# A change to a kernel

A Trainium2 kernel in raw Bass. Each change is traced through the code before it is run; then its result is given, and at the end why.

## The inputs

From the reference program:

~~~python
kernel_name = 'mk_conv_attn_hybrid_d2_conv_nhwc256_r2_70dcaf'
~~~

The reference program's inputs, by name, type and shape:

~~~text
x: float32 [32, 32, 32, 128]
L0_conv_Wq: float32 [128, 128]
L0_conv_bq: float32 [128]
L0_conv_Wk: float32 [128, 128]
L0_conv_bk: float32 [128]
L0_conv_Wv: float32 [128, 128]
L0_conv_bv: float32 [128]
L0_conv_Wo: float32 [128, 128]
L0_conv_bo: float32 [128]
L0_conv_logit_scale: float32 [8, 1, 1]
L0_conv_cpb_w1: float32 [256, 2]
L0_conv_cpb_b1: float32 [256]
L0_conv_cpb_w2: float32 [8, 256]
L1_attn_Wqkv: float32 [128, 384]
L1_attn_Wproj: float32 [128, 128]
L1_attn_bproj: float32 [128]
L1_ffn_gate_w: float32 [128, 8]
L1_ffn_gate_b: float32 [8]
L1_ffn_W1: float32 [8, 128, 256]
L1_ffn_b1: float32 [8, 256]
L1_ffn_W2: float32 [8, 256, 128]
L1_ffn_b2: float32 [8, 128]
~~~

## The kernel

This version passes the check below. Parts that the changes do not touch are left out, as marked.

~~~python
from contextlib import ExitStack
import concourse.bass as bass
import numpy as np
from concourse import mybir
P = 128
IMAGES, SIDE, D = 32, 32, 128
TOKENS = SIDE * SIDE
TILES = TOKENS // P
ROWS = P // SIDE
HALF = TOKENS // 2
WS, SHIFT = 8, 4
WTOK = WS * WS
WINDOWS = TOKENS // WTOK
HA, DA = 8, 16
PAIRS = HA // 2
HB, DB = 4, 32
RADIUS = 32
E, HID = 8, 256
CH = HID // P
GROUP = 4
GATE_N, GATE_STRIDE = 96, 56
REL = 2 * WS - 1
GATE_PARTS = 3
# ... lines 24 to 26 left out
ALU = mybir.AluOpType
ACT = mybir.ActivationFunctionType
AX_X = mybir.AxisListType.X
EXP_LN_SET = "natural_log_exp_and_others"
GELU_SET = "gelu_and_others"
NORM_SHIFT = 20
LN2 = float(np.log(2.0))
NORM_CAP = 1e12
MASKED = -1e30
CONST = {}
def _columns():
    at = 0
    for name, width in (("identity", P), ("group_mean", P), ("head_ones", P), ("head_mask_a", HA), ("head_mask_b", HB),
                        ("tri", E * E), ("mask_a", 4 * WTOK), ("mask_b", P), ("ones_a", DB), ("ones_b", DB)):
        CONST[name] = (at, at + width)
        at += width
    return at
CONST_WIDTH = _columns()
def shape_constants():
    c = np.zeros((P, CONST_WIDTH), np.float32)
    def put(name, value):
        a, _ = CONST[name]
        value = np.asarray(value, np.float32)
        c[:value.shape[0], a:a + value.shape[1]] = value
# ... lines 51 to 59 left out
    put("tri", np.broadcast_to((e[None] < e[:, None]).reshape(1, -1), (P, E * E)))
    img = np.zeros((SIDE, SIDE), np.int32)
    cuts = (slice(0, -WS), slice(-WS, -SHIFT), slice(-SHIFT, None))
    for a, hs in enumerate(cuts):
        for b, ws in enumerate(cuts):
            img[hs, ws] = 3 * a + b
    win = img.reshape(SIDE // WS, WS, SIDE // WS, WS).transpose(0, 2, 1, 3).reshape(SIDE // WS, SIDE // WS, WTOK)
    for bottom in range(2):
        for right in range(2):
# ... lines 69 to 71 left out
            c[:, a:a + WTOK] = m
    n = SIDE * (ch // SIDE) + (ch % SIDE + SHIFT) % SIDE
    d = n[:, None] - n[None]
    put("mask_b", np.where((d >= 0) & (d <= RADIUS), 0.0, MASKED))
    r = np.arange(-(WS - 1), WS, dtype=np.float32)
    tbl = np.stack(np.meshgrid(r, r, indexing="ij"), axis=-1) / (WS - 1) * 8.0
    tbl = (np.sign(tbl) * np.log2(np.abs(tbl) + 1.0) / np.log2(8.0)).reshape(-1, 2)
    table = tbl[::-1].T.astype(np.float32)
    q = ch % WTOK
    unfold = np.stack([(np.arange(WS)[:, None] == WS - 1 - q[None] % WS) & (WS - 1 - q[None] // WS == py)
                       for py in range(WS)], axis=1).astype(np.float32).reshape(WS, WS * P)
    return c, table, unfold
def expert_selectors():
    s = np.zeros((GATE_PARTS * E, E, P), np.float32)
    for e in range(E):
        s[e::E, e] = 1.0
    return s.reshape(GATE_PARTS * E, E * P)
def count(image, per, k):
    if isinstance(image, int):
        image, k = (image, k) if 0 <= image < IMAGES else ((0, 0) if image < 0 else (IMAGES, 0))
        v = image * per + k
        return v if v > 0 else None
    return image * per + k
def hybrid_kernel(nc, x, wq, bq, wk, bk, wv, bv, wo, bo, logit_scale, cpb_w1, cpb_b1, cpb_w2,
                  w_qkv, w_proj, b_proj, gate_w, gate_b, w1, b1, w2, b2, consts, rel_table, unfold, selectors, out):
    scratch = nc.dram_tensor("rel_bias_scratch", [HA, REL * REL], F32)
    x_rolled = x.rearrange("a (t r) c d -> a r c t d", r=ROWS)
    out_rolled = out.rearrange("a (t r) c d -> a r c t d", r=ROWS)
    col_pieces = (((0, SIDE - SHIFT), (SHIFT, SIDE)), ((SIDE - SHIFT, SIDE), (0, SHIFT)))
    IO_DMAS = ROWS * len(col_pieces)
    with ExitStack() as ctx:
        def sb(name, shape, dt=F32):
            return ctx.enter_context(nc.sbuf_tensor(name, shape, dt))
        def bank(name):
            return ctx.enter_context(nc.psum_tensor(name, [P, HALF], F32))
        def sem(name):
            return ctx.enter_context(nc.semaphore(name))
        k = sb("k_consts", [P, CONST_WIDTH])
        def const(name, rows=P):
            a, b = CONST[name]
            return k[0:rows, a:b]
        ident = const("identity")
        sel = sb("expert_sel", [GATE_PARTS * E, E * P], BF16)
        ident16 = sb("ident16", [P, P], BF16)
        head_ones = sb("head_ones", [P, P], F32R)
        wq_s, wk_s, wv_s, wo_s = (sb(n, [P, P]) for n in ("wq_s", "wk_s", "wv_s", "wo_s"))
        wqkv_s = sb("wqkv_s", [P, 3 * P])
        wp_s = sb("wp_s", [P, P])
        gw_s = sb("gw_s", [P, GATE_N])
        w1_h = sb("w1_h", [P, E * HID], F32R)
        w1_l = sb("w1_l", [P, E * HID], F32R)
        w2_h = sb("w2_h", [P, E * CH * P], F32R)
        w2_l = sb("w2_l", [P, E * CH * P], F32R)
        b1_s = sb("b1_s", [P, E * CH])
        b2_s = sb("b2_s", [GATE_PARTS * E, P])
        b2_p = sb("b2_p", [GATE_PARTS * E, GATE_PARTS, P], BF16)
        b2_r = sb("b2_r", [GATE_PARTS * E, 2, P])
        cols = sb("cols", [P, 8])
        row_a = sb("row_a", [P, P])
        row_b = sb("row_b", [P, P])
# ... lines 132 to 154 left out
        rs_b = sb("rs_b", [P, 3, TILES])
        xt_b = sb("xt_b", [P, TOKENS])
        q_b = sb("q_b", [P, TOKENS])
        k_b = sb("k_b", [P, TOKENS])
        km_b = sb("km_b", [P, 2, HB, P])
        v_b = sb("v_b", [P, TOKENS])
        ot_b = sb("ot_b", [P, TOKENS])
        t2 = sb("t2", [P, TILES, D])
        st_c = sb("st_c", [P, TILES, 6])
        mv_c = sb("mv_c", [P, TILES, 2])
        rs_c = sb("rs_c", [P, 3, TILES])
        xn_c = sb("xn_c", [P, TILES, D])
        xh_c = sb("xh_c", [P, TOKENS], F32R)
        xl_c = sb("xl_c", [P, TOKENS], F32R)
        lg = sb("lg", [P, TILES, E])
        pr = sb("pr", [P, TILES, E])
        col_c = sb("col_c", [P, 3, TILES])
        rank_c = sb("rank_c", [P, TILES, E])
        cw = sb("cw", [P, 3, TILES, E])
        cw3 = sb("cw3", [P, TILES, GATE_PARTS, E], BF16)
        cwt = sb("cwt", [GATE_PARTS * E, TOKENS], BF16)
        hid = sb("hid", [P, 8, HALF])
        hid_h = sb("hid_h", [P, 8, HALF], F32R)
        hid_l = sb("hid_l", [P, 4, HALF], F32R)
        xt_c = hid[:, 0:2, :].rearrange("p a n -> p (a n)")
        xn_b = hid[:, 2:4, :].rearrange("p a (t d) -> p (a t) d", d=D)
        cmp_c = [hid[:, 4 + n, :].rearrange("p (t e f) -> p t e f", t=TILES, e=E) for n in range(2)]
        sq_h, sq_l = [hid_h[:, n, :] for n in range(4)], [hid_l[:, n, :] for n in range(4)]
        y_s = sb("y_s", [P, HALF])
        hid_s = hid[:, 0:2, 0:REL * REL]
        rel_s = hid[0:HA, 2, 0:REL * REL]
        tab_s = hid[0:2, 3, 0:REL * REL]
        unf_s = hid[0:WS, 4:6, :].rearrange("p a n -> p (a n)")[:, 0:HA * REL * WS].rearrange("p (y w) -> p y w", w=WS)
        fold_s = hid[0:WS, 6:8, :].rearrange("p a n -> p (a n)")
        s_sb = [sb("s_sb_a", [P, HA, WTOK]), sb("s_sb_b", [P, HB, P])]
        mx_s = [sb("mx_a", [P, HA]), sb("mx_b", [P, HB])]
        p_sb = [sb("p_sb_a", [P, 4, P]), sb("p_sb_b", [P, 4, P])]
        pt_sb = [sb("pt_sb_a", [P, 4, P]), sb("pt_sb_b", [P, 4, P])]
        sum_inv = sb("sum_inv", [P, 2 * P])
        Z = [bank("bank_z0"), bank("bank_z1")]
        Y, W, SA, SB, T, O = (bank(n) for n in ("bank_y", "bank_w", "bank_sa", "bank_sb", "bank_t", "bank_o"))
        loaded = sem("loaded")
        setup = sem("setup")
        setup_act = sem("setup_act")
        w_split = sem("w_split")
        sq_high, sq_low = sem("sq_high"), sem("sq_low")
        xs_ready = sem("xs_ready")
        bias_io = sem("bias_io")
        ready = sem("ready")
        x_in, x_copied, res_ready = sem("x_in"), sem("x_copied"), sem("res_ready")
        gn = sem("gn")
        xt_a_ready = sem("xt_a_ready")
        qk_ready, qk_sb, sq_ready, ss_ready, ln_ready, rn_ready, qn_ready, km_ready, av_ready, av_sb = (
            sem(n) for n in ("qk_ready", "qk_sb", "sq_ready", "ss_ready", "ln_ready", "rn_ready", "qn_ready",
                             "km_ready", "av_ready", "av_sb"))
        outa_ready, outb_ready = sem("outa_ready"), sem("outb_ready")
        ln_b, ln_c = sem("ln_b"), sem("ln_c")
        t1b_ready = sem("t1b_ready")
        bqk_ready, bq_sb, bk_sb, bkm_ready, bv_ready, bv_sb = (
            sem(n) for n in ("bqk_ready", "bq_sb", "bk_sb", "bkm_ready", "bv_ready", "bv_sb"))
        gate = sem("gate")
        two = ("a", "b")
        s_ready, s_added, s_max, s_sub, p_ready, pt_ready, pt_copied, o_ready, o_norm = (
            [sem(f"{n}_{w}") for w in two] for n in ("s_ready", "s_added", "s_max", "s_sub", "p_ready", "pt_ready",
                                                     "pt_copied", "o_ready", "o_norm"))
        web_ready, z_ready, gelu_ready, hw_ready, hi_ready, lo_pool, lo_dve, y_done, y_copied, yt_ready, fin_ready, stored = (
            sem(n) for n in ("web_ready", "z_ready", "gelu_ready", "hw_ready", "hi_ready", "lo_pool", "lo_dve", "y_done", "y_copied", "yt_ready",
                             "fin_ready", "stored"))
        sum_logs, sums_inverted = sem("sum_logs"), sem("sums_inverted")
        STEPS = TILES + 1
        LN_STEPS, GN_STEPS, GATE_STEPS = 33, 18, 21
        DVE_LOW = 3
        UNITS = 4 * TILES
        def need(eng, s, image, per, kth):
            v = count(image, per, kth)
            if v is not None:
                eng.wait_ge(s, v)
        def schedule(eng, body):
            def peeled(i):
                body(i, i < IMAGES, 1 <= i <= IMAGES, i >= 2, i + 1 < IMAGES)
            for i in range(3):
                peeled(i)
            with eng.Fori(3, IMAGES - 1) as i:
                body(i, True, True, True, True)
            for i in range(IMAGES - 1, IMAGES + 2):
                peeled(i)
        def unit(t, m):
            return t // 4, 2 * (t % 4) + m // 2, m % 2
        def low_part(c, t, m):
            if m == DVE_LOW:
                return lo_dve, c, TILES, t + 1
            return lo_pool, c, 3 * TILES, 3 * t + m + 1
        block = ctx.enter_context(nc.Block())
        loads = [(k[:], consts), (tab_s, rel_table), (fold_s, unfold), (sel[:], selectors), (wq_s[:], wq), (wk_s[:], wk), (wv_s[:], wv), (wo_s[:], wo),
                 (wqkv_s[:], w_qkv), (wp_s[:], w_proj), (gw_s[:, 0:E], gate_w),
                 (w1_s.rearrange("p (e n) -> p e n", e=E), w1.rearrange("e p n -> p e n")),
                 (w2_s.rearrange("p (e c n) -> p e c n", e=E, c=CH), w2.rearrange("e (c p) n -> p e c n", p=P)), (b1_s[:], b1),
                 (cols[:, 0:1], bq), (cols[:, 1:2], bk), (cols[:, 2:3], bv), (cols[:, 3:4], logit_scale),
                 (row_b[:], b_proj.to_broadcast([P, P])), (bo_s[:], bo.to_broadcast([P, P])),
                 (gb_s[:], gate_b.to_broadcast([P, E])), (cw1_s[:], cpb_w1), (cb1_s[:], cpb_b1),
                 (cw2_s[:], cpb_w2.rearrange("(c p) n -> p c n", p=P))]
        loads += [(b2_s[E * g:E * g + E, :], b2) for g in range(GATE_PARTS)]
        @block.sync
        def _(sp):
            for dst, src in loads:
                sp.dma_start(dst, src).then_inc(loaded, 16)
            def load_image(i):
                for r in range(ROWS):
                    for (p0, p1), (c0, c1) in col_pieces:
                        sp.dma_start(xin[SIDE * r + p0:SIDE * r + p1, :, :], x_rolled[i, r, c0:c1, :, :]).then_inc(x_in, 16)
            def store_image(c):
                for r in range(ROWS):
                    for (p0, p1), (c0, c1) in col_pieces:
                        sp.dma_start(out_rolled[c, r, c0:c1, :, :], xn_c[SIDE * r + p0:SIDE * r + p1, :, :]).then_inc(stored, 16)
            load_image(0)
            sp.wait_ge(setup, 9)
            sp.dma_start(scratch.ap(), rel_s).then_inc(bias_io, 16)
            sp.wait_ge(bias_io, 16)
            unfolded = bass.AP(scratch, 0, [[1, WS], [REL, HA * REL], [1, WS]])
            sp.dma_start(unf_s, unfolded).then_inc(bias_io, 16)
            def body(i, do_a, do_b, do_c, do_next):
                a, b, c = i, i - 1, i - 2
                if not isinstance(i, int) or i >= 3:
                    need(sp, fin_ready, c - 1, 2, 2)
                    store_image(c - 1)
                if do_a:
                    need(sp, x_in, a, 16 * IO_DMAS, 16 * IO_DMAS)
                    need(sp, ln_b, b, LN_STEPS, 2)
                    sp.dma_start(x_res[:], xin[:]).then_inc(x_copied, 16)
                if do_next:
                    need(sp, xt_a_ready, a, 2, 2)
                    need(sp, x_copied, a, 16, 16)
                    load_image(i + 1)
            schedule(sp, body)
            need(sp, fin_ready, IMAGES - 1, 2, 2)
            store_image(IMAGES - 1)
            sp.wait_ge(stored, 16 * IO_DMAS * IMAGES)
        @block.tensor
        def _(pe):
            mm, tr = pe.matmul, pe.transpose
            pe.wait_ge(loaded, 16 * len(loads))
            for c in range(CH):
                last = mm(Z[c][:, 0:REL * REL], cw1_s[:, c * P:(c + 1) * P], tab_s, start=True, stop=True)
            last.then_inc(setup, 1)
            pe.wait_ge(setup, 3)
            for c in range(CH):
                last = mm(Y[0:HA, 0:REL * REL], cw2_s[:, c, :], hid_s[:, c, :], start=(c == 0), stop=(c == CH - 1))
            last.then_inc(setup, 1)
            mm(W[:, 0:P], cols[:, 2:3].to_broadcast([P, P]), wo_s[:], start=True, stop=True).then_inc(setup, 1)
            pe.wait_ge(bias_io, 32)
            for py in range(WS):
                last = mm(SA[:, :].rearrange("p (h n) -> p h n", h=HA), fold_s[:, py * P:py * P + P],
                          unf_s.rearrange("p (h y) w -> p h (y w)", h=HA)[:, :, py * WS:py * WS + WTOK],
                          start=(py == 0), stop=(py == WS - 1))
            last.then_inc(setup, 1)
            pe.wait_ge(ready, 3)
            def tokens(j):
                return slice(P * j, P * j + P)
            def rolled(t):
                return (t - SHIFT // ROWS) % TILES
            def window(w):
                return slice(WTOK * w, WTOK * w + WTOK)
            q_flat = qk_a[:, 0:2, :].rearrange("p a n -> p (a n)")
            def image_half(f, h, free):
                need(pe, x_in, f, 16 * IO_DMAS, 16 * IO_DMAS)
                free()
                for j in range(4):
                    tile = (4 * h + j + SHIFT // ROWS) % TILES
                    last = tr(T[:, P * j:P * j + P], xin[:, tile, :], ident)
                last.then_inc(xt_a_ready, 1)
            def group_stats(f, step, free):
                need(pe, gn, f, GN_STEPS, step - 1)
                free()
                if step == 6:
                    mm(O[:, 0:2], const("group_mean"), gstat[:, 12:14], start=True, stop=True).then_inc(gn, 1)
                else:
                    mm(O[:, 2:3], const("group_mean"), gstat[:, 17:18], start=True, stop=True).then_inc(gn, 1)
            def queries(f, h):
                need(pe, gn, f, GN_STEPS, GN_STEPS)
                need(pe, gelu_ready, f - 3, UNITS, UNITS)
                mm(Z[h][:, :], wq_s[:], xn_a[:, HALF * h:HALF * h + HALF], start=True, stop=True).then_inc(qk_ready, 1)
            def window_values(a, g, dst):
                need(pe, qk_sb, a, 4, g + 1)
                for j in range(4):
                    for half in range(2):
                        last = mm(dst[WTOK * half:WTOK * half + WTOK, P * j:P * j + P],
                                  xn_a[:, window(4 * g + j)], wv_s[:], start=True, stop=True)
                last.then_inc(av_ready, 1)
            def banded_values(a, b, c):
                for h, dst in enumerate((T, O)):
                    need(pe, ln_ready, a, 4, 3 + h)
                    if h == 0:
                        need(pe, pt_copied[0], b, TILES, TILES)
                        need(pe, pt_copied[1], b - 1, TILES, TILES)
                        need(pe, fin_ready, c - 1, 2, 2)
                    else:
                        need(pe, o_norm[0], b, TILES, TILES)
# ... lines 352 to 356 left out
            def squared_norms(a, n, dst):
                need(pe, sq_low, a, 4, n + 1)
                need(pe, av_sb, a, 8, 2 * n + 2)
                mm(dst[:, :], head_ones[:], sq_h[n], start=True, stop=False)
                mm(dst[:, :], head_ones[:], sq_l[n], start=False, stop=True).then_inc(ss_ready, 1)
            def banded_out(h, dst):
                for j in range(4):
                    last = mm(dst[:, P * j:P * j + P], ot_b[:, tokens(4 * h + j)], wp_s[:], start=True, stop=True)
                last.then_inc(outb_ready, 1)
            def prepare(i, do_a, do_b, do_c):
                a, b, c = i, i - 1, i - 2
                def last_y_free():
                    need(pe, pt_copied[0], b, TILES, TILES)
                    need(pe, pt_copied[1], b - 1, TILES, TILES)
                    need(pe, fin_ready, c - 1, 2, 1)
                if do_c:
                    need(pe, o_norm[1], c, TILES, TILES)
                    need(pe, hw_ready, c - 1, UNITS, UNITS)
                    banded_out(1, W)
                if 0 <= i - 3 or not isinstance(i, int):
                    transposed_y(1, c - 1, last_y_free)
                if do_c:
                    need(pe, y_copied, c - 1, 2, 2)
                    banded_out(0, Y)
                if do_b:
# ... lines 382 to 389 left out
                if do_a:
# ... lines 391 to 393 left out
                    need(pe, pt_copied[1], b - 1, TILES, TILES)
                    need(pe, fin_ready, c - 1, 2, 2)
                    need(pe, o_norm[0], b, TILES, TILES)
                    need(pe, o_norm[1], b - 1, TILES, TILES)
# ... lines 398 to 402 left out
                if do_c:
                    need(pe, ln_c, c, LN_STEPS, 29)
                    for h, dst in enumerate((Y, W)):
                        for j in range(4):
                            last = tr(dst[:, P * j:P * j + P], xn_c[:, 4 * h + j, :], ident)
                        last.then_inc(ln_c, 1)
                if do_a:
# ... lines 410 to 425 left out
                if do_b:
                    need(pe, ln_b, b, LN_STEPS, 33)
                    for n, (w0, dst) in enumerate(((0, SA), (0, SB), (P, Z[0]), (P, Z[1]))):
                        h = n % 2
                        if n >= 2:
                            need(pe, ln_ready, a, 4, n - 1)
                            need(pe, gelu_ready, c - 1, UNITS, UNITS)
                        mm(dst[:, :], wqkv_s[:, w0:w0 + P], xt_b[:, HALF * h:HALF * h + HALF],
                           start=True, stop=True).then_inc(bqk_ready, 1)
            def gate_rows(c):
                need(pe, gate, c, GATE_STEPS, 19)
                wt = W[:, :].bitcast(BF16)
                for t in range(TILES):
                    last = tr(wt[0:GATE_PARTS * E, tokens(t)], cw3[:, t, :, :].rearrange("p g e -> p (g e)"), ident16[:])
                last.then_inc(gate, 1)
            def expert_bias(c, half):
                need(pe, gate, c, GATE_STEPS, 21)
                if half == 0:
                    need(pe, xs_ready, c, 4, 4)
                else:
                    need(pe, y_copied, c, 2, 1)
                for g in range(GATE_PARTS):
                    mm(Y[:, :], b2_p[:, g, :], cwt[:, HALF * half:HALF * half + HALF], start=(g == 0), stop=False)
            def scores(t, w, a, b):
                if w == 0:
# ... lines 451 to 467 left out
            def bank_t_free(t, use, a, b, c, all_on):
                extra = {2: (gn, a + 1, GN_STEPS, 1), 3: (gn, a + 1, GN_STEPS, 2), 5: (fin_ready, c, 2, 1)}
                probs_a, probs_b = (pt_copied[0], a, TILES, t), (pt_copied[1], b, TILES, t)
                last_probs = [(pt_copied[1], b, TILES, t - 1), (pt_copied[0], a, TILES, t - 1)]
# ... lines 472 to 483 left out
            def transposed_probs(t, w, n, free):
                need(pe, p_ready[w], n, TILES, t + 1)
                free()
                for j in range(4):
                    last = tr(T[:, P * j:P * j + P], p_sb[w][:, j, :], ident)
                last.then_inc(pt_ready[w], 1)
# ... lines 490 to 517 left out
            def spread_weights(t, j, c):
                e, half = 2 * (t % 4) + j, t // 4
                if t == 0 and j == 0:
                    need(pe, gate, c, GATE_STEPS, 21)
                else:
                    need(pe, hw_ready, c, UNITS, 4 * t + 2 * j)
                mm(W[:, :], sel[:, e * P:(e + 1) * P], cwt[:, HALF * half:HALF * half + HALF],
                   start=True, stop=True).then_inc(web_ready, 1)
            def hidden(t, m, b, c):
                half, e, ch = unit(t, m)
                if 4 * t + m < 2:
                    need(pe, xs_ready, c, 4, 4)
                    need(pe, bk_sb, b, 2, 1 + m)
                    need(pe, ln_ready, b + 1, 4, 1 + m)
                else:
                    need(pe, gelu_ready, c, UNITS, 4 * t + m - 1)
                w = slice(HID * e + P * ch, HID * e + P * ch + P)
                x = slice(HALF * half, HALF * half + HALF)
                mm(Z[m % 2][:, :], w1_h[:, w], xh_c[:, x], start=True, stop=False)
                mm(Z[m % 2][:, :], w1_h[:, w], xl_c[:, x], start=False, stop=False)
                mm(Z[m % 2][:, :], w1_l[:, w], xh_c[:, x], start=False, stop=True).then_inc(z_ready, 1)
            def expert_out(t, m, c):
                half, e, ch = unit(t, m)
                if t % 4 == 0 and m == 0:
                    expert_bias(c, half)
                w, slot = slice(P * (CH * e + ch), P * (CH * e + ch) + P), 4 * (t % 2) + m
                need(pe, hi_ready, c, UNITS, 4 * t + m + 1)
                mm(Y[:, :], w2_h[:, w], hid_h[:, slot, :], start=False, stop=False)
                mm(Y[:, :], w2_l[:, w], hid_h[:, slot, :], start=False, stop=False)
                need(pe, *low_part(c, t, m))
                mm(Y[:, :], w2_h[:, w], hid_l[:, m, :], start=False, stop=(t % 4 == 3 and m == 3)).then_inc(y_done, 1)
            def transposed_y(half, c, free):
                need(pe, y_copied, c, 2, half + 1)
                free()
                for j in range(4):
                    last = tr(T[:, P * j:P * j + P], y_s[:, P * j:P * j + P], ident)
                last.then_inc(yt_ready, 1)
            for h in range(2):
                image_half(0, h, lambda: need(pe, gn, 0, GN_STEPS, h))
# ... lines 557 to 566 left out
                    def t_free(use):
                        return lambda: bank_t_free(t, use, a, b, c, all_on)
                    def o_free():
                        need(pe, o_norm[1], b, TILES, t - 1)
                        need(pe, o_norm[0], a, TILES, t - 1)
                    def stats_read():
                        if do_next and t in (5, 6):
                            need(pe, gn, a + 1, GN_STEPS, 7 if t == 5 else 11)
# ... lines 575 to 631 left out
            schedule(pe, body)
            last_c = IMAGES - 1
            transposed_y(1, last_c, lambda: need(pe, fin_ready, last_c, 2, 1))
        @block.scalar
        def _(act):
# ... lines 637 to 644 left out
            def image_copy(f, h):
                need(act, xt_a_ready, f, 2, h + 1)
                need(act, qn_ready, f - 1, 4, 4)
                func(xraw[:, HALF * h:HALF * h + HALF], T[:, :], ACT.Copy).then_inc(gn, 1)
            def group_rstd(f):
                need(act, gn, f, GN_STEPS, 11)
                func(gstat[:, 19:20], gstat[:, 18:19], ACT.Ln, bias=eps5[:, 0:1]).then_inc(gn, 1)
                need(act, gn, f, GN_STEPS, 12)
                func(gstat[:, 20:21], gstat[:, 19:20], ACT.Exp, scale=-0.5).then_inc(gn, 1)
            def layer_rstd(s, n, mv, rs):
                need(act, s, n, LN_STEPS, 18)
                func(rs[:, 0, :], mv[:, :, 1], ACT.Ln, bias=eps5[:, 0:1]).then_inc(s, 1)
                need(act, s, n, LN_STEPS, 19)
                func(rs[:, 1, :], rs[:, 0, :], ACT.Exp, scale=-0.5).then_inc(s, 1)
            def layer_copy(s, n, banks, dst):
                for h, src in enumerate(banks):
                    need(act, s, n, LN_STEPS, 31 + h)
                    func(dst[:, HALF * h:HALF * h + HALF], src[:, :], ACT.Copy).then_inc(s, 1)
            def queries_keys(f, n, src):
                need(act, s_ready[0], f - 1, TILES, TILES)
                need(act, km_ready, f - 1, TILES, TILES)
                need(act, qk_ready, f, 4, n + 1)
                func(qk_a[:, n, :], src[:, :], ACT.Identity, bias=cols[:, n // 2:n // 2 + 1]).then_inc(qk_sb, 1)
# ... lines 668 to 674 left out
            def body(i, do_a, do_b, do_c, do_next):
                a, b, c = i, i - 1, i - 2
                def window_values(g, src):
                    need(act, av_ready, a, 4, g + 1)
                    for par in range(2):
                        ps = slice(WTOK * par, WTOK * par + WTOK)
                        v = src[ps, :].rearrange("p (w j e c) -> p w j e c", w=4, j=PAIRS, e=2)
                        dst = v_a[ps, 4 * g:4 * g + 4, :].rearrange("p w (j e c) -> p w j e c", j=PAIRS, e=2)
                        func(dst[:, :, :, par, :], v[:, :, :, par, :], ACT.Copy).then_inc(av_sb, 1)
                def high_squares(n):
                    need(act, sq_ready, a, 4, n + 1)
                    need(act, y_done, c - 1, UNITS, UNITS)
                    func(sq_h[n], sq_a[:, n, :], ACT.Copy).then_inc(sq_high, 1)
                if do_a:
# ... lines 689 to 707 left out
                def log_norm(n, src):
                    need(act, ss_ready, a, 4, n + 1)
                    func(sq_a[:, n, :], src[:, :], ACT.Ln, bias=eps5[:, 1:2], scale=2.0 ** NORM_SHIFT).then_inc(ln_ready, 1)
                if do_c:
                    need(act, z_ready, c - 1, UNITS, UNITS)
                    for h in (1, 0):
                        src = (Y, W)[h]
                        func(xh_c[:, HALF * h:HALF * h + HALF], src[:, :], ACT.Copy).then_inc(xs_ready, 1)
                if do_a:
                    for n, src in enumerate((*Z, T, O)):
                        log_norm(n, src)
                if do_c:
                    need(act, gate, c, GATE_STEPS, 4)
                    func(pr[:, :, :], lg[:, :, :], ACT.Exp).then_inc(gate, 1)
                if do_a:
                    for n in (2, 0, 3, 1):
                        need(act, ln_ready, a, 4, n + 1)
                        func(sq_a[:, n, :], sq_a[:, n, :], ACT.Exp, scale=-0.5,
                             bias=eps5[:, 2 + n // 2:3 + n // 2]).then_inc(rn_ready, 1)
                if do_c:
                    act.preload_act_table_set(GELU_SET)
                if do_b:
                    need(act, bkm_ready, b - 1, TILES, TILES)
                    for h in range(2):
                        need(act, bqk_ready, b, 4, 3 + h)
                        func(k_b[:, HALF * h:HALF * h + HALF], Z[h][:, :], ACT.Copy).then_inc(bk_sb, 1)
                    need(act, s_ready[1], b - 1, TILES, TILES)
                    for h, src in enumerate((SA, SB)):
                        need(act, bqk_ready, b, 4, 1 + h)
                        func(q_b[:, HALF * h:HALF * h + HALF], src[:, :], ACT.Copy).then_inc(bq_sb, 1)
                for t in range(STEPS):
                    now, before = t < TILES, t > 0
                    def gelu(m):
                        _, e, ch = unit(t, m)
                        need(act, z_ready, c, UNITS, 4 * t + m + 1)
                        if t >= 2:
                            need(act, *low_part(c, t - 2, m))
                        else:
                            need(act, *low_part(c - 1, TILES - 2 + t, m))
                        func(hid[:, 4 * (t % 2) + m, :], Z[m % 2][:, :], ACT.Gelu,
                             bias=b1_s[:, CH * e + ch:CH * e + ch + 1]).then_inc(gelu_ready, 1)
                    def probs_copy(w, n):
                        need(act, pt_ready[w], n, TILES, t)
                        if t >= 2:
                            need(act, o_ready[w], n, TILES, t - 1)
                        else:
                            need(act, o_ready[w], n - 1, TILES, TILES)
                        func(pt_sb[w][:, :, :].rearrange("p j n -> p (j n)"), T[:, :], ACT.Copy).then_inc(pt_copied[w], 1)
                    def probs(w, n):
                        need(act, s_sub[w], n, TILES, t + 1)
                        need(act, pt_ready[w], n, TILES, t)
                        func(p_sb[w][:, :, :].rearrange("p j n -> p (j n)"), s_sb[w][:, :, :].rearrange("p h n -> p (h n)"),
                             ACT.Exp, scale=1.0 if w == 0 else float(DB) ** -0.5).then_inc(p_ready[w], 1)
                    if do_c and now:
                        gelu(0)
                        gelu(1)
                    if do_b and t == 0:
                        for h, src in enumerate((T, O)):
                            need(act, bv_ready, b, 2, h + 1)
                            need(act, o_ready[1], b - 1, TILES, TILES)
                            func(v_b[:, HALF * h:HALF * h + HALF], src[:, :], ACT.Copy).then_inc(bv_sb, 1)
                    if do_c and t == 0:
                        need(act, gate, c, GATE_STEPS, 20)
                        func(cwt[:, :], W[:, :].bitcast(BF16)[0:GATE_PARTS * E, :], ACT.Copy).then_inc(gate, 1)
                    if do_a and before:
# ... lines 773 to 805 left out
                    if do_c and t == 4:
                        need(act, y_done, c, UNITS, 4 * t)
                        func(y_s[:, :], Y[:, :], ACT.Copy).then_inc(y_copied, 1)
                if do_c:
                    need(act, y_done, c, UNITS, UNITS)
                    need(act, yt_ready, c, 2, 1)
                    func(y_s[:, :], Y[:, :], ACT.Copy).then_inc(y_copied, 1)
            schedule(act, body)
        @block.gpsimd
        def _(pool):
            pool.memset(v_a[:, :, :], 0.0).then_inc(setup_act, 1)
            pool.wait_ge(ready, 3)
            def low_hidden(eng, c, t, m):
                slot = 4 * (t % 2) + m
                need(eng, hi_ready, c, UNITS, 4 * t + m + 1)
                if t > 0:
                    need(eng, y_done, c, UNITS, 4 * (t - 1) + m + 1)
                eng.tensor_tensor(hid_l[:, m, :], hid[:, slot, :], hid_h[:, slot, :].bitcast(F32),
                                  ALU.subtract).then_inc(low_part(c, t, m)[0], 1)
            def masked_keys(w, n, t):
# ... lines 826 to 837 left out
            def body(i, do_a, do_b, do_c, do_next):
                a, b, c = i, i - 1, i - 2
                def squares(pair):
                    for n in pair:
                        need(pool, qk_sb, a, 4, n + 1)
                        if n < 2:
                            need(pool, gn, a, GN_STEPS, GN_STEPS)
                        pool.tensor_tensor(sq_a[:, n, :], qk_a[:, n, :], qk_a[:, n, :], ALU.mult).then_inc(sq_ready, 1)
                    for n in pair:
                        need(pool, sq_high, a, 4, n + 1)
                        pool.tensor_tensor(sq_l[n], sq_a[:, n, :], sq_h[n].bitcast(F32), ALU.subtract).then_inc(sq_low, 1)
                if do_a:
                    squares((0, 1))
                    squares((2, 3))
                if do_c:
                    need(pool, z_ready, c - 1, UNITS, UNITS)
                    for h in (1, 0):
                        need(pool, xs_ready, c, 4, 2)
                        span = slice(HALF * h, HALF * h + HALF)
                        pool.tensor_tensor(xl_c[:, span], xt_c[:, span], xh_c[:, span].bitcast(F32),
                                           ALU.subtract).then_inc(xs_ready, 1)
                if do_b:
                    need(pool, ln_b, b, LN_STEPS, 29)
                    pool.tensor_tensor(t1[:, :, :], t1[:, :, :], row_b[:, None, :].to_broadcast([P, TILES, D]),
                                       ALU.add).then_inc(t1b_ready, 1)
                if do_a:
                    masked_keys(0, a, 0)
                if do_b:
                    masked_keys(1, b, 0)
                for t in range(TILES):
                    if t + 1 < TILES:
                        if do_a:
                            masked_keys(0, a, t + 1)
                        if do_b:
                            masked_keys(1, b, t + 1)
                    for w, n, on, s, m, width in ((0, a, do_a, s_sb[0], mx_s[0], WTOK), (1, b, do_b, s_sb[1], mx_s[1], P)):
                        if on:
                            need(pool, s_max[w], n, TILES, t + 1)
                            h = (HA, HB)[w]
                            pool.tensor_tensor(s[:, :, :], s[:, :, :], m[:, :, None].to_broadcast([P, h, width]),
                                               ALU.subtract).then_inc(s_sub[w], 1)
                    if do_c:
                        for chunk in range(4):
                            if chunk != DVE_LOW:
                                low_hidden(pool, c, t, chunk)
                    if t == 1 and do_a:
                        need(pool, x_copied, a, 16, 16)
                        pool.tensor_tensor(x_res[:, :, :], x_res[:, :, :], row_a[:, None, :].to_broadcast([P, TILES, D]),
                                           ALU.add).then_inc(res_ready, 1)
            schedule(pool, body)
        @block.vector
        def _(dve):
            tt, ts, stt = dve.tensor_tensor, dve.tensor_scalar, dve.scalar_tensor_tensor
            dve.memset(gw_s[:, E:], 0.0)
            dve.wait_ge(loaded, 16 * len(loads))
            dve.tensor_copy(w1_h[:], w1_s).then_inc(w_split, 1)
            dve.tensor_copy(w2_h[:], w2_s).then_inc(w_split, 1)
            dve.wait_ge(w_split, 2)
            tt(w1_l[:], w1_s, w1_h[:].bitcast(F32), ALU.subtract).then_inc(w_split, 1)
            tt(w2_l[:], w2_s, w2_h[:].bitcast(F32), ALU.subtract).then_inc(w_split, 1)
            dve.wait_ge(setup, 1)
            for c in range(CH):
                ts(hid_s[:, c, :], Z[c][:, 0:REL * REL], cb1_s[:, c:c + 1], 0.0, ALU.add, ALU.max).then_inc(setup, 1)
            dve.wait_ge(setup, 5)
            dve.wait_ge(setup_act, 2)
            tt(row_a[:], W[:, 0:P], bo_s[:], ALU.add).then_inc(setup, 1)
            ts(rel_s, rel_s, 1.0, None, ALU.add).then_inc(setup, 1)
            dve.wait_ge(setup, 7)
# ... lines 906 to 909 left out
            for kind in range(4):
                a = CONST["mask_a"][0] + kind * WTOK
                last = tt(bias_a[:, kind, :, :], SA[:, :].rearrange("p (h n) -> p h n", h=HA),
                          k[:, None, a:a + WTOK].to_broadcast([P, HA, WTOK]), ALU.add)
            last.then_inc(setup, 1)
# ... lines 915 to 925 left out
            dve.wait_ge(setup, 14)
            tt(b2_r[:, 0, :], b2_s[:], b2_p[:, 0, :], ALU.subtract).then_inc(setup, 1)
            dve.wait_ge(setup, 15)
            dve.tensor_copy(b2_p[:, 1, :], b2_r[:, 0, :]).then_inc(setup, 1)
            dve.wait_ge(setup, 16)
            tt(b2_r[:, 1, :], b2_r[:, 0, :], b2_p[:, 1, :], ALU.subtract).then_inc(setup, 1)
            dve.wait_ge(setup, 17)
            dve.wait_ge(w_split, 4)
            dve.tensor_copy(b2_p[:, 2, :], b2_r[:, 1, :]).then_inc(ready, 3)
            def residual(s, n, banks, old, new):
                for h, src in enumerate(banks):
                    tt(new[:, 4 * h:4 * h + 4, :].rearrange("p t d -> p (t d)"), src[:, :],
                       old[:, 4 * h:4 * h + 4, :].rearrange("p t d -> p (t d)"), ALU.add).then_inc(s, 1)
            def layer_norm_stats(s, n, tok, st, mv):
                need(dve, s, n, LN_STEPS, 2)
                for t in range(TILES):
                    dve.bn_stats(st[:, t, :], tok[:, t, :]).then_inc(s, 1)
                need(dve, s, n, LN_STEPS, 10)
                dve.memset(pad[:, 0:1], 0.0)
                for t in range(TILES):
                    dve.bn_aggr(mv[:, t, :], st[:, t, :]).then_inc(s, 1)
            def layer_norm_apply(s, n, tok, mv, rs, xn):
                need(dve, s, n, LN_STEPS, 20)
                stt(rs[:, 2, :], mv[:, :, 0], -1.0, rs[:, 1, :], ALU.mult, ALU.mult).then_inc(s, 1)
                need(dve, s, n, LN_STEPS, 21)
                for t in range(TILES):
                    ts(xn[:, t, :], tok[:, t, :], rs[:, 1, t:t + 1], rs[:, 2, t:t + 1], ALU.mult, ALU.add).then_inc(s, 1)
            def group_norm_stats(f):
                for h in range(2):
                    need(dve, gn, f, GN_STEPS, 2)
                    dve.bn_stats(gstat[:, 6 * h:6 * h + 6], xraw[:, HALF * h:HALF * h + HALF]).then_inc(gn, 1)
                need(dve, gn, f, GN_STEPS, 4)
                dve.memset(pad[:, 1:2], 0.0)
                dve.bn_aggr(gstat[:, 12:14], gstat[:, 0:12]).then_inc(gn, 1)
            def group_norm_means(f):
                need(dve, gn, f, GN_STEPS, 6)
                dve.tensor_copy(gstat[:, 14:16], O[:, 0:2]).then_inc(gn, 1)
                need(dve, gn, f, GN_STEPS, 7)
                tt(gstat[:, 16:17], gstat[:, 12:13], gstat[:, 14:15], ALU.subtract).then_inc(gn, 1)
                need(dve, gn, f, GN_STEPS, 8)
                tt(gstat[:, 17:18], gstat[:, 16:17], gstat[:, 16:17], ALU.mult).then_inc(gn, 1)
            def group_norm_variance(f):
                need(dve, gn, f, GN_STEPS, 10)
                tt(gstat[:, 18:19], O[:, 2:3], gstat[:, 15:16], ALU.add).then_inc(gn, 1)
            def group_norm_apply(a):
                need(dve, gn, a, GN_STEPS, 13)
                need(dve, av_ready, a - 1, 4, 4)
                stt(gstat[:, 21:22], gstat[:, 14:15], -1.0, gstat[:, 20:21], ALU.mult, ALU.mult).then_inc(gn, 1)
                need(dve, gn, a, GN_STEPS, 14)
                for wi in range(SIDE // WS):
                    span = slice(WS * SIDE * wi, WS * SIDE * (wi + 1))
                    ts(xn_a[:, span].rearrange("p (w y x) -> p y w x", y=WS, x=WS),
                       xraw[:, span].rearrange("p (y w x) -> p y w x", y=WS, x=WS),
                       gstat[:, 20:21], gstat[:, 21:22], ALU.mult, ALU.add).then_inc(gn, 1)
            def gate_weights(c, first):
                def step(n):
                    need(dve, gate, c, GATE_STEPS, n)
# ... lines 983 to 985 left out
                if first == 0:
                    step(1)
                    tt(lg[:, :, :], W[:, 0:TILES * GATE_STRIDE].rearrange("p (t n) -> p t n", t=TILES)[:, :, 0:E],
                       gb_s[:, None, :].to_broadcast([P, TILES, E]), ALU.add).then_inc(gate, 1)
                    step(2)
                    dve.tensor_reduce(col_c[:, 0, :], lg[:, :, :], AX_X, ALU.max).then_inc(gate, 1)
                    step(3)
                    tt(lg[:, :, :], lg[:, :, :], col_c[:, 0, :, None].to_broadcast([P, TILES, E]), ALU.subtract).then_inc(gate, 1)
                    return
                step(5)
# ... lines 996 to 998 left out
                step(7)
                tt(pb, pb, col_c[:, 2, :, None].to_broadcast([P, TILES, E]), ALU.mult).then_inc(gate, 1)
                step(8)
                other, own = pr[:, :, None, :].to_broadcast(shape), pr[:, :, :, None].to_broadcast(shape)
                tt(ge, other, own, ALU.is_equal).then_inc(gate, 1)
                tt(gt, other, own, ALU.is_gt).then_inc(gate, 1)
                step(10)
                flat0 = ge.rearrange("p t e f -> p t (e f)")
                flat1 = gt.rearrange("p t e f -> p t (e f)")
                tt(flat0, flat0, const("tri")[:, None, :].to_broadcast([P, TILES, E * E]), ALU.mult).then_inc(gate, 1)
                step(11)
                tt(flat1, flat1, flat0, ALU.add).then_inc(gate, 1)
                step(12)
                dve.tensor_reduce(rank_c[:, :, :], gt, AX_X, ALU.add).then_inc(gate, 1)
                step(13)
                stt(cw[:, 0, :, :], rank_c[:, :, :], 2.0, pb, ALU.is_lt, ALU.mult).then_inc(gate, 1)
                step(14)
                dve.tensor_copy(cw3[:, :, 0, :], cw[:, 0, :, :]).then_inc(gate, 1)
                step(15)
                tt(cw[:, 1, :, :], cw[:, 0, :, :], cw3[:, :, 0, :], ALU.subtract).then_inc(gate, 1)
                step(16)
                dve.tensor_copy(cw3[:, :, 1, :], cw[:, 1, :, :]).then_inc(gate, 1)
                step(17)
                tt(cw[:, 2, :, :], cw[:, 1, :, :], cw3[:, :, 1, :], ALU.subtract).then_inc(gate, 1)
                step(18)
                dve.tensor_copy(cw3[:, :, 2, :], cw[:, 2, :, :]).then_inc(gate, 1)
            group_norm_stats(0)
            group_norm_means(0)
            group_norm_variance(0)
            group_norm_apply(0)
            def final_add(c, half):
                need(dve, yt_ready, c, 2, half + 1)
                tt(xn_c[:, 4 * half:4 * half + 4, :].rearrange("p t d -> p (t d)"), T[:, :],
                   t2[:, 4 * half:4 * half + 4, :].rearrange("p t d -> p (t d)"), ALU.add).then_inc(fin_ready, 1)
            def body(i, do_a, do_b, do_c, do_next):
                a, b, c = i, i - 1, i - 2
                if not isinstance(i, int) or i >= 3:
                    final_add(c - 1, 1)
                if do_c:
                    need(dve, outb_ready, c, 2, 2)
                    need(dve, t1b_ready, c, 1, 1)
                    need(dve, fin_ready, c - 1, 2, 2)
                    residual(ln_c, c, (Y, W), t1, t2)
                    layer_norm_stats(ln_c, c, t2, st_c, mv_c)
                if do_b:
                    need(dve, outa_ready, b, 2, 2)
                    need(dve, res_ready, b, 1, 1)
                    need(dve, ln_c, c, LN_STEPS, 2)
                    need(dve, ln_b, b - 1, LN_STEPS, LN_STEPS)
                    residual(ln_b, b, (SA, SB), x_res, t1)
                if do_c:
                    need(dve, stored, c - 1, 16 * IO_DMAS, 16 * IO_DMAS)
                    layer_norm_apply(ln_c, c, t2, mv_c, rs_c, xn_c)
                if do_b:
                    layer_norm_stats(ln_b, b, t1, st_b, mv_b)
                    layer_norm_apply(ln_b, b, t1, mv_b, rs_b, xn_b)
                if do_b:
                    for h, src in enumerate((SA, SB)):
                        need(dve, ln_b, b, LN_STEPS, 31 + h)
                        need(dve, bv_ready, b - 1, 2, 2)
                        dve.tensor_copy(xt_b[:, HALF * h:HALF * h + HALF], src[:, :]).then_inc(ln_b, 1)
                if do_c:
                    gate_weights(c, 0)
                def unit_vectors(n):
                    need(dve, rn_ready, a, 4, 1 + (2, 0, 3, 1).index(n))
                    cap = cols[:, 6:7] if n < 2 else NORM_CAP
                    stt(qk_a[:, n, :], sq_a[:, n, :], cap, qk_a[:, n, :], ALU.min, ALU.mult).then_inc(qn_ready, 1)
                if do_a:
                    unit_vectors(2)
                    unit_vectors(0)
                if do_c:
                    gate_weights(c, 5)
                for t in range(STEPS):
                    now, before = t < TILES, t > 0
                    def biased(w, n):
                        need(dve, s_ready[w], n, TILES, t + 1)
                        if t > 0:
                            need(dve, p_ready[w], n, TILES, t)
                        else:
                            need(dve, p_ready[w], n - 1, TILES, TILES)
                        if w == 0:
                            kind = 2 * (t // 6) + t % 2
                            tt(s_sb[0][:, :, :].rearrange("p h n -> p (h n)"), SA[:, :],
                               bias_a[:, kind, :, :].rearrange("p h n -> p (h n)"), ALU.add).then_inc(s_added[0], 1)
                        else:
                            tt(s_sb[1][:, :, :], SB[:, :].rearrange("p (h n) -> p h n", h=HB),
                               const("mask_b")[:, None, :].to_broadcast([P, HB, P]), ALU.add).then_inc(s_added[1], 1)
                        need(dve, s_added[w], n, TILES, t + 1)
                        dve.tensor_reduce(mx_s[w][:], s_sb[w][:, :, :], AX_X, ALU.max).then_inc(s_max[w], 1)
                    def weigh(m):
                        slot = hid[:, 4 * (t % 2) + m, :]
                        need(dve, gelu_ready, c, UNITS, 4 * t + m + 1)
                        need(dve, web_ready, c, 2 * TILES, 2 * t + m // 2 + 1)
                        tt(slot, slot, W[:, :], ALU.mult).then_inc(hw_ready, 1)
                    def high_hidden(m):
                        slot = 4 * (t % 2) + m
                        need(dve, hw_ready, c, UNITS, 4 * t + m + 1)
                        if t >= 2:
                            need(dve, y_done, c, UNITS, 4 * (t - 2) + m + 1)
                        else:
                            need(dve, y_done, c - 1, UNITS, UNITS)
                        dve.tensor_copy(hid_h[:, slot, :], hid[:, slot, :]).then_inc(hi_ready, 1)
                    def low_hidden(m):
                        slot = 4 * (t % 2) + m
                        need(dve, hi_ready, c, UNITS, 4 * t + m + 1)
                        if t > 0:
                            need(dve, y_done, c, UNITS, 4 * (t - 1) + m + 1)
                        tt(hid_l[:, m, :], hid[:, slot, :], hid_h[:, slot, :].bitcast(F32),
                           ALU.subtract).then_inc(lo_dve, 1)
                    def normalised():
                        dve.wait_ge(sums_inverted, i * TILES + t)
                        if do_a:
                            need(dve, outa_ready, a - 1, 2, 2)
                            y0, x0 = WS * ((t - 1) // 2), 2 * WS * ((t - 1) % 2)
                            dst = ot_a[:, :].rearrange("p (y x) -> p y x", x=SIDE)[:, y0:y0 + WS, x0:x0 + 2 * WS]
                            tt(dst.rearrange("p y (w x) -> p w y x", w=2),
                               O[:, 0:P].rearrange("p (w y x) -> p w y x", w=2, y=WS),
                               sum_inv[:, 0:P].rearrange("p (w y x) -> p w y x", w=2, y=WS), ALU.mult).then_inc(o_norm[0], 1)
                        if do_b:
                            need(dve, outb_ready, b - 1, 2, 2)
                            tt(ot_b[:, P * (t - 1):P * t], O[:, P:2 * P], sum_inv[:, P:2 * P], ALU.mult).then_inc(o_norm[1], 1)
                    if do_next and t == 4:
                        group_norm_stats(a + 1)
# ... lines 1122 to 1149 left out
            schedule(dve, body)
            final_add(IMAGES - 1, 1)
_INPUTS = ["x", "wq", "bq", "wk", "bk", "wv", "bv", "wo", "bo", "logit_scale", "cpb_w1", "cpb_b1", "cpb_w2",
           "w_qkv", "w_proj", "b_proj", "gate_w", "gate_b", "w1", "b1", "w2", "b2", "consts", "rel_table", "unfold", "selectors"]
def kernel(x, L0_conv_Wq, L0_conv_bq, L0_conv_Wk, L0_conv_bk, L0_conv_Wv, L0_conv_bv, L0_conv_Wo, L0_conv_bo,
# ... lines 1155 to 1170 left out
    for name in _INPUTS:
        v = np.ascontiguousarray(arrays[name])
        feeds[f"in_{name}_dram"] = v
        args.append(nc.dram_tensor(f"in_{name}_dram", v.shape, mybir.dt.from_np(v.dtype), kind="ExternalInput").ap())
    args.append(nc.dram_tensor("out_0_dram", (IMAGES, SIDE, SIDE, D), F32, kind="ExternalOutput").ap())
# ... lines 1176 to 1178 left out
~~~

## The check

Each version is built for the chip and then run in the instruction-level simulator with its race detector on. The run must end, and the outputs must be finite and agree with the reference within bounds. A version can fail by a data race, a semaphore race, a deadlock, NaN or inf, wrong values, a read of memory that it has not written, or a refusal by the build. The simulator fills memory that was never written with NaN and refuses most reads of bytes that still belong to an earlier tile.

## Change 1, to the kernel above

~~~diff
--- before.py
+++ after.py
@@ -181,6 +181,7 @@
         cmp_c = [hid[:, 4 + n, :].rearrange("p (t e f) -> p t e f", t=TILES, e=E) for n in range(2)]
         sq_h, sq_l = [hid_h[:, n, :] for n in range(4)], [hid_l[:, n, :] for n in range(4)]
         y_s = sb("y_s", [P, HALF])
+        result = [xn_c[:, 0:4, :], hid[:, 6, :].rearrange("p (t d) -> p t d", d=D)]
         hid_s = hid[:, 0:2, 0:REL * REL]
         rel_s = hid[0:HA, 2, 0:REL * REL]
         tab_s = hid[0:2, 3, 0:REL * REL]
@@ -217,9 +218,10 @@
         s_ready, s_added, s_max, s_sub, p_ready, pt_ready, pt_copied, o_ready, o_norm = (
             [sem(f"{n}_{w}") for w in two] for n in ("s_ready", "s_added", "s_max", "s_sub", "p_ready", "pt_ready",
                                                      "pt_copied", "o_ready", "o_norm"))
-        web_ready, z_ready, gelu_ready, hw_ready, hi_ready, lo_pool, lo_dve, y_done, y_copied, yt_ready, fin_ready, stored = (
+        web_ready, z_ready, gelu_ready, hw_ready, hi_ready, lo_pool, lo_dve, y_done, y_copied, yt_ready, fin_ready = (
             sem(n) for n in ("web_ready", "z_ready", "gelu_ready", "hw_ready", "hi_ready", "lo_pool", "lo_dve", "y_done", "y_copied", "yt_ready",
-                             "fin_ready", "stored"))
+                             "fin_ready"))
+        stored = [sem("stored_0"), sem("stored_1")]
         sum_logs, sums_inverted = sem("sum_logs"), sem("sums_inverted")
         STEPS = TILES + 1
         LN_STEPS, GN_STEPS, GATE_STEPS = 33, 18, 21
@@ -262,10 +264,12 @@
                 for r in range(ROWS):
                     for (p0, p1), (c0, c1) in col_pieces:
                         sp.dma_start(xin[SIDE * r + p0:SIDE * r + p1, :, :], x_rolled[i, r, c0:c1, :, :]).then_inc(x_in, 16)
-            def store_image(c):
+            def store_half(c, half):
+                need(sp, fin_ready, c, 2, half + 1)
                 for r in range(ROWS):
                     for (p0, p1), (c0, c1) in col_pieces:
-                        sp.dma_start(out_rolled[c, r, c0:c1, :, :], xn_c[SIDE * r + p0:SIDE * r + p1, :, :]).then_inc(stored, 16)
+                        sp.dma_start(out_rolled[c, r, c0:c1, 4 * half:4 * half + 4, :],
+                                     result[half][SIDE * r + p0:SIDE * r + p1, :, :]).then_inc(stored[half], 16)
             load_image(0)
             sp.wait_ge(setup, 9)
             sp.dma_start(scratch.ap(), rel_s).then_inc(bias_io, 16)
@@ -275,8 +279,7 @@
             def body(i, do_a, do_b, do_c, do_next):
                 a, b, c = i, i - 1, i - 2
                 if not isinstance(i, int) or i >= 3:
-                    need(sp, fin_ready, c - 1, 2, 2)
-                    store_image(c - 1)
+                    store_half(c - 1, 1)
                 if do_a:
                     need(sp, x_in, a, 16 * IO_DMAS, 16 * IO_DMAS)
                     need(sp, ln_b, b, LN_STEPS, 2)
@@ -285,10 +288,12 @@
                     need(sp, xt_a_ready, a, 2, 2)
                     need(sp, x_copied, a, 16, 16)
                     load_image(i + 1)
+                if do_c:
+                    store_half(c, 0)
             schedule(sp, body)
-            need(sp, fin_ready, IMAGES - 1, 2, 2)
-            store_image(IMAGES - 1)
-            sp.wait_ge(stored, 16 * IO_DMAS * IMAGES)
+            store_half(IMAGES - 1, 1)
+            for half in range(2):
+                sp.wait_ge(stored[half], 16 * IO_DMAS * IMAGES)
         @block.tensor
         def _(pe):
             mm, tr = pe.matmul, pe.transpose
@@ -740,6 +745,8 @@
                     def gelu(m):
                         _, e, ch = unit(t, m)
                         need(act, z_ready, c, UNITS, 4 * t + m + 1)
+                        if t == 1 and m == 2:
+                            need(act, stored[1], c - 1, 16 * IO_DMAS, 16 * IO_DMAS)
                         if t >= 2:
                             need(act, *low_part(c, t - 2, m))
                         else:
@@ -1028,7 +1035,7 @@
             group_norm_apply(0)
             def final_add(c, half):
                 need(dve, yt_ready, c, 2, half + 1)
-                tt(xn_c[:, 4 * half:4 * half + 4, :].rearrange("p t d -> p (t d)"), T[:, :],
+                tt(result[half].rearrange("p t d -> p (t d)"), T[:, :],
                    t2[:, 4 * half:4 * half + 4, :].rearrange("p t d -> p (t d)"), ALU.add).then_inc(fin_ready, 1)
             def body(i, do_a, do_b, do_c, do_next):
                 a, b, c = i, i - 1, i - 2
@@ -1047,7 +1054,7 @@
                     need(dve, ln_b, b - 1, LN_STEPS, LN_STEPS)
                     residual(ln_b, b, (SA, SB), x_res, t1)
                 if do_c:
-                    need(dve, stored, c - 1, 16 * IO_DMAS, 16 * IO_DMAS)
+                    need(dve, stored[0], c - 1, 16 * IO_DMAS, 16 * IO_DMAS)
                     layer_norm_apply(ln_c, c, t2, mv_c, rs_c, xn_c)
                 if do_b:
                     layer_norm_stats(ln_b, b, t1, st_b, mv_b)
~~~

### Trace

1. Hunks in order.
 - `result` names two destinations: `xn_c[:, 0:4, :]` and `hid[:, 6, :]` viewed `[P, 4, 128]`. No new allocation.
 - `stored` becomes a list of two semaphores.
 - `store_image` becomes `store_half(c, half)`, with the `fin_ready` wait inside and half of the tile dimension per DMA.
 - SP body: the start stores half 1 of c-1; a new end of body stores half 0 of c.
 - SP tail: half 1 of image 31, then waits on both semaphores.
 - ScalarE `gelu`: a new wait on `stored[1]` at t=1, m=2.
 - VectorE `final_add`: its output goes to `result[half]`.
 - VectorE: the wait before `layer_norm_apply` is on `stored[0]` only.

2. Shapes. `HALF` is 512, so `hid[:, 6, :]` holds 512 F32 per partition, which is 4 x 128. In `final_add`, `result[half].rearrange("p t d -> p (t d)")` gives [128, 512], as do T and the `t2` half. `out_rolled[c, r, c0:c1, 4 * half:4 * half + 4, :]` has dims (28 or 4, 4, 128). The source rows are 28 or 4 partitions by (4, 128), so both sides agree. SIDE/ROWS = 8 tiles, so tiles 0..3 and 4..7 cover the output. VectorE reads T (PSUM) and `t2` (SBUF) and writes SBUF in F32: one PSUM input, which the Trainium skill's PSUM page allows. The DMA touches only SBUF and DRAM, and later dims stay within the partition. Legal.

3. Who else owns hid slot 6? The aliases printed include `xt_c` (slots 0, 1), `xn_b` (2, 3), `cmp_c` (4, 5), `sq_*` (in `hid_h`/`hid_l`, not `hid`), and setup's `fold_s` (6, 7 on partitions 0..7). In the main loop the slot is `4 * (t % 2) + m`, so slot 6 is m=2 with t=1, 3, 5, 7. `fold_s` is read by TensorE before `pe.wait_ge(ready, 3)`, far ahead of the first `final_add(.., 1)` at i=3. The remaining users are gelu, weigh, high and low parts.

4. Does `final_add(c-1, 1)` overwrite slot 6 while t=7, m=2 of image c-1 is still being read? It waits `need(dve, yt_ready, c, 2, half + 1)`, count 2 of that image. That comes from `transposed_y(1, ...)`, behind `y_copied` 2, which ScalarE issues after `need(act, y_done, c, UNITS, UNITS)`. TensorE's unit t=7, m=2 waited on `hi_ready` and on `low_part`, whose increment is attached to GpSimd's subtraction reading `hid[:, slot, :]`. So weigh, copy and GpSimd's read of slot 6 are complete before the overwrite; the chain of completion counts closes it.

5. Can ScalarE write slot 6 for the next image before the store has read it? First such write: image c, t=1, m=2, and the added line is `need(act, stored[1], c - 1, 16 * IO_DMAS, 16 * IO_DMAS)`. IO_DMAS = 4 x 2 = 8, so per image 128. For c=0, `count(-1, 128, 128)` gives (0, 0), v=0, no wait: right, since no result has been placed. For c=1 the threshold is 128; in the Fori trip i=10, c=8: 7*128+128 = 1024, the total after images 0..7. For c=31: 3968. Since `stored[1]` can only reach it after `fin_ready` 2(c-1)+2, the wait also orders gelu after VectorE's write. Where gelu(2) is called lies in left-out lines, but the wait is within the function and ahead of `func`. Uses t=3, 5, 7 follow on the same queue.

6. Can partial DMA completions meet a wait early? The DMA page of the Trainium skill warns of this where transfers for a later count share the semaphore. For `stored[1]`, image c's DMAs are issued only after `fin_ready` 2c+2, which follows all of image c's units, hence ScalarE's wait for image c-1. For `stored[0]`, image c's DMAs need `fin_ready` 2c+1, which comes after VectorE's program-ordered wait on image c-1 before `layer_norm_apply`. At each wait only the increments being awaited can be outstanding, so the full multiple means all landed.

7. `xn_c` after the reduced wait. `layer_norm_apply(c)` writes all eight tiles. Tiles 0..3 were read by half-0 stores of c-1, and `stored[0]` at (c-1)*128+128 covers them. Tiles 4..7 are no longer stored from there; their other printed reader is TensorE's transpose for `ln_c`. For image c-1 that finished before the experts ran, and VectorE has since waited on `yt_ready` of c-1 in `final_add(c-1, 1)`. That transposes' increment precedes `yt_ready` in TensorE order, and the skill states that matmuls complete in program order. Tiles 4..7 are therefore free too.

8. Is half 0 overwritten early by `final_add(c, 0)`? Its call is in the left-out lines of the VectorE body; the destination for half 0 is the same bytes as before. It needs `yt_ready` 2c+1, past `y_copied` 1 and therefore past the transposes of `xn_c` for image c. The earlier store of c-1 was already awaited in the same body. No new hazard there.

9. SP order. i=2: store (0, 0). i=3: store (0, 1), copy `x_res`, load image 4, store (1, 0). Trip i=10: (7, 1), copy, load 11, (8, 0). i=33: (30, 1), then (31, 0); tail (31, 1). Half 0 covers c=0..31; half 1 covers 0..30 and 31. Both final waits are 128*32 = 4096, which matches the issued totals.

10. Could SP's new end-of-body wait hang? It blocks on `fin_ready` 2c+1, made by VectorE in body i. What body i needs from SP was issued before, including `x_copied` for a, `load_image(i+1)` for TensorE's next image, `store_half(c-1, 0)` for VectorE's `stored[0]` wait, and `store_half(c-1, 1)` for ScalarE's gelu wait. The next SP items, `store_half(c, 1)` and the copy of image i+1, serve body i+1 and later ones only. Formerly SP's next wait was the stronger `fin_ready` 2c+2, so the added wait is implied by the one behind it.

11. Could the gelu wait hang? It needs the store issued at the start of SP body i, after `fin_ready` 2(c-1)+2, which is the first VectorE item of body i. That needs `transposed_y(1, c-1)` in TensorE's `prepare`, before the units of c, and ScalarE's second `y_copied` of c-1 at the end of its earlier body. `banded_out(1, W)` before the transpose needs only `o_norm` and `hw_ready` from earlier work. None of these waits on gelu of image c, so no cycle forms in the printed lines.

12. T bank. `fin_ready` still increments with the VectorE read of T, in the order half 0 then half 1; `prepare`'s `fin_ready` waits keep their counts. Parts of `prepare` and `bank_t_free` are left out, but their thresholds are unaltered. A split `stored` adds one semaphore to roughly seventy, against the 256 on the core, of which some are reserved.

13. Weighing. No fault was found. The riskiest new access is ScalarE's gelu writing slot 6 while DMAs still read the former image's second half from it; the `stored[1]` wait at t=1, m=2 closes it, and the `y_done`/`y_copied`/`yt_ready` chain closes the opposite direction. The forecast is that the version passes; the remaining doubt is in the left-out loop lines.

Verdict before the run: it passes the check (chance of passing: 92 in 100).

### Result

The version passed the check.

## Why change 1 passed

A near version failed with a semaphore race:

~~~text
SemaphoreRace: DVE (I-9253) waits for semaphore $165 stored >= 128, which can be met by SP (I-130) (incremented it to 16), SP (I-131) (incremented it to 32), SP (I-132) (incremented it to 48), SP (I-133) (incremented it to 64), SP (I-134) (incremented it to 80), SP (I-135) (incremented it to 96), SP (I-136) (incremented it to 112), SP (I-137) (incremented it to 128) and also by SP (I-156) (incremented it to 144), SP (I-161) (incremented it to 160), SP (I-166) (incremented it to 176), SP (I-171) (incremented it to 192), SP (I-176) (incremented it to 208), SP (I-181) (incremented it to 224), SP (I-186) (incremented it to 240), SP (I-191) (incremented it to 256): on hardware the wait may pass a [cut]
~~~

From that version to this one (the hunks that bear on the fault; 3 others are left out):

~~~diff
--- before.py
+++ after.py
@@ -220,7 +219,8 @@
             [sem(f"{n}_{w}") for w in two] for n in ("s_ready", "s_added", "s_max", "s_sub", "p_ready", "pt_ready",
                                                      "pt_copied", "o_ready", "o_norm"))
-        web_ready, z_ready, gelu_ready, hw_ready, hi_ready, lo_pool, lo_dve, y_done, y_copied, yt_ready, fin_ready, stored = (
+        web_ready, z_ready, gelu_ready, hw_ready, hi_ready, lo_pool, lo_dve, y_done, y_copied, yt_ready, fin_ready = (
             sem(n) for n in ("web_ready", "z_ready", "gelu_ready", "hw_ready", "hi_ready", "lo_pool", "lo_dve", "y_done", "y_copied", "yt_ready",
-                             "fin_ready", "stored"))
+                             "fin_ready"))
+        stored = [sem("stored_0"), sem("stored_1")]
         sum_logs, sums_inverted = sem("sum_logs"), sem("sums_inverted")
         STEPS = TILES + 1
@@ -270,5 +270,5 @@
                     for (p0, p1), (c0, c1) in col_pieces:
                         sp.dma_start(out_rolled[c, r, c0:c1, 4 * half:4 * half + 4, :],
-                                     result[half][SIDE * r + p0:SIDE * r + p1, :, :]).then_inc(stored, 16)
+                                     result[half][SIDE * r + p0:SIDE * r + p1, :, :]).then_inc(stored[half], 16)
             load_image(0)
             sp.wait_ge(setup, 9)
@@ -1054,5 +1055,5 @@
                     residual(ln_b, b, (SA, SB), x_res, t1)
                 if do_c:
-                    need(dve, stored, c - 1, STORES, STORES // 2)
+                    need(dve, stored[0], c - 1, 16 * IO_DMAS, 16 * IO_DMAS)
                     layer_norm_apply(ln_c, c, t2, mv_c, rs_c, xn_c)
                 if do_b:
~~~

The change most easily breaks at `layer_norm_apply`, which rewrites `xn_c` while stores of its first half may still read it. The near version counted both halves on one semaphore. Its DVE wait for c=1 is `STORES // 2`: 128. Half 0 of image 0 is 8 DMAs of 16, reaching 128. Half 1 is issued after `fin_ready` 2, which `final_add(0, 1)` raises earlier in that same DVE body, so its 8 DMAs can be in flight too. The message lists both groups: I-130 to I-137, and I-156 to I-191 going on to 256.

The deciding rule is in the message and in the Trainium skill's DMA page: with two DMAs in flight on one semaphore, later completions can fill the count before the earlier data has landed.

Here `.then_inc(stored[half], 16)` separates the groups, and DVE waits on `stored[0]`. Image c's half-0 DMAs need `fin_ready` 2c+1, which comes after that wait, so only awaited increments are outstanding. `stored[1]` likewise guards gelu's rewrite of slot 6. Before the change a single `stored` was safe: an image was stored whole, by 8 DMAs, and the next image's followed the wait.

The trace in hindsight. Step 6 decided it: it asked whether another transfer's completions could meet a wait, and showed that for each of the two semaphores only the awaited increments can be outstanding. In the near version other increments can be outstanding, and that is its fault. Recounted and right: 8 DMAs and 128 per half, 1024 at c=8, 3968 at c=31, 4096 at the tail, about 69 semaphores. The calls of `gelu(2)` and `final_add(c, 0)` are left out, so steps 5 and 8 rest partly on unseen lines, as does step 12 on `bank_t_free`. The pass settles those for this run in the simulator, and the absence of a deadlock asked about in steps 10 and 11. Behaviour on a chip is not run.

To carry over. When one group of DMA stores is split into two that are awaited separately, check whether the second group's increments can be in flight at the first group's wait without being ordered after the first group's increments; if so, each group needs its own semaphore, or that order must be added.
